# A change to a kernel

A Trainium2 kernel in Tile for eight cores. Each change is traced through the code before it is run; then its result is given, and at the end why.

## The inputs

From the reference program:

~~~python
kernel_name = 'mk_xattn_ffn_d1_seqx_r8_09ea27'
~~~

The reference program's inputs, by name, type and shape, before any split over the cores:

~~~text
x: bfloat16 [16, 64, 256]
ctx_2048: bfloat16 [16, 64, 256]
L0_xattn_w: bfloat16 [256]
L0_xattn_u: bfloat16 [256]
L0_ffn_gate_w: bfloat16 [256, 32]
L0_ffn_w_gate: bfloat16 [32, 256, 96]
L0_ffn_w_up: bfloat16 [32, 256, 96]
L0_ffn_w_down: bfloat16 [32, 96, 256]
~~~

## The kernel

This version passes the check below.

~~~python
import concourse.bass as bass
from concourse import mybir
from concourse.libnrt import PhysicalAddress, get_dma_mask_from_physical, logical_to_physical_core_id
ALU = mybir.AluOpType
AF = mybir.ActivationFunctionType
ENG = mybir.EngineType
F32 = mybir.dt.float32
BF16 = mybir.dt.bfloat16
GROUP = [list(range(8))]
RMAX = 40.0
BANKS = {"g": 2, "u": 3, "misc": 1, "x2": 1, "o": 1}
def input_shard_spec():
    cores = ("core_a", "core_b", "hbm")
    s = (cores, None, None)
    return {"x": s, "ctx_2048": s, "L0_ffn_w_gate": s, "L0_ffn_w_up": s}
def kernel(tc, ins, outs):
    nc = tc.nc
    out = outs[0]
    with tc.sbuf_pool(name="sb", bufs=1) as sb, tc.psum_pool(name="ps", bufs=1) as ps:
        wh = [sb.tile([128, 8, 8, 96], BF16, name=f"wh{i}") for i in range(2)]
        every = sb.tile([128, 8, 32], BF16, name="every")
        allr = sb.tile([128, 8, 256], BF16, name="allr")
        with tc.manual_schedule(engines={ENG.PE, ENG.Activation, ENG.DVE, ENG.Pool, ENG.SP}):
            with tc.collective(replica_groups=GROUP, shared_outs=[wh[0][:], wh[1][:], every[:], allr[:]],
                               sems=6) as cc:
                body(tc, nc, ins, out, sb, ps, cc, wh, every, allr)
def body(tc, nc, ins, out, sb, ps, cc, wh, every, allr):
    def S(shape, dt, name):
        return sb.tile(shape, dt, name=name)
    def P(shape, dt, name, tag="misc"):
        return ps.tile(shape, dt, name=name, tag=tag, bufs=BANKS[tag])
    V, A_, G, T, SP = nc.vector, nc.scalar, nc.gpsimd, nc.tensor, nc.sync
    x_sb = S([128, 256], BF16, "x_sb")
    ctx_sb = S([128, 256], BF16, "ctx_sb")
    w_sb = S([128, 2], BF16, "w_sb")
    u_sb = S([128, 2], BF16, "u_sb")
    gw = S([128, 2, 32], BF16, "gw")
    ws = [S([128, 8, 96], BF16, f"ws{i}") for i in range(2)]
    wd = [S([128, 6, 256], BF16, f"wd{i}") for i in range(4)]
    def load_shard(eng, src, gu, h):
        eng.dma_start(out=ws[h][:, 4 * gu:4 * gu + 4, :],
                      in_=ins[src][2 * h:2 * h + 2, :, :].rearrange("e (k p) i -> p (e k) i", k=2))
    def load_down(eng, e):
        eng.dma_start(out=wd[e][:].rearrange("p j c -> p (j c)"),
                      in_=ins["L0_ffn_w_down"][:, :, :].rearrange("(r e) (q j) c -> e r q (j c)", r=8, q=16)[e])
    SP.dma_start(out=x_sb[:], in_=ins["x"][:, :, :].rearrange("b t c -> (b t) c"))
    load_shard(A_, "L0_ffn_w_gate", 0, 0)
    load_shard(A_, "L0_ffn_w_up", 1, 0)
    A_.preload_act_table_set("natural_log_exp_and_others")
    SP.dma_start(out=w_sb[:], in_=ins["L0_xattn_w"][:].rearrange("(j p) -> p j", j=2))
    SP.dma_start(out=ctx_sb[:], in_=ins["ctx_2048"][:, :, :].rearrange("b t c -> (b t) c"))
    load_shard(SP, "L0_ffn_w_gate", 0, 1)
    SP.dma_start(out=u_sb[:], in_=ins["L0_xattn_u"][:].rearrange("(j p) -> p j", j=2))
    load_shard(SP, "L0_ffn_w_up", 1, 1)
    SP.dma_start(out=gw[:], in_=ins["L0_ffn_gate_w"][:, :].rearrange("(j p) e -> p j e", j=2))
    z = S([128, 256], BF16, "z")
    idf = S([128, 128], F32, "idf")
    idb = S([128, 128], BF16, "idb")
    nid = S([128, 128], BF16, "nid")
    sut = S([128, 128], BF16, "sut")
    one = S([128, 128], BF16, "one")
    before = S([128, 12], BF16, "before")
    delta = S([128, 32], BF16, "delta")
    pick = S([128, 2, 32], BF16, "pick")
    cnt = S([128, 2], BF16, "cnt")
    V.memset(z[:], 0.0)
    G.memset(idf[:], 1.0)
    G.affine_select(out=idf[:], in_=idf[:], compare_op=ALU.is_equal, fill=0.0, base=0,
                    pattern=[[-1, 128]], channel_multiplier=1)
    V.tensor_copy(idb[:], idf[:])
    V.tensor_scalar(out=nid[:], in0=idf[:], scalar1=-1.0, scalar2=None, op0=ALU.mult)
    Wt, O, SS, PQ = [], [], [], []
    for j in range(2):
        Wt.append(S([128, 2, 64], F32, f"Wt{j}"))
        O.append(S([128, 128], F32, f"O{j}"))
        t = S([128, 2, 64], F32, f"SS{j}")
        G.memset(t[:, :, 0:1], 1e30)
        SS.append(t)
        t = S([128, 2, 130], BF16, f"PQ{j}")
        G.memset(t[:, :, 0:2], 0.0)
        PQ.append(t)
    G.memset(one[:], 1.0)
    G.affine_select(out=sut[:], in_=one[:], compare_op=ALU.is_gt, fill=0.0, base=0,
                    pattern=[[1, 128]], channel_multiplier=-1)
    for j in range(2):
        G.tensor_copy(Wt[j][:], w_sb[:, j:j + 1].unsqueeze(2).to_broadcast([128, 2, 64]))
        G.memset(Wt[j][:, :, 0:1], -1e38)
    uw = S([128, 2], F32, "uw")
    ruw = S([128, 2], F32, "ruw")
    sems = cc.sems
    def share(h):
        inc = cc.remote_dma_broadcast_einops(
            wh[h][:], ws[h][:], remote_sem=sems[h],
            repeat="R p a f -> S p a R f")
        cc.wait_inc(sems[h], inc, acquire=[wh[h][:]])
    share(0)
    G.tensor_tensor(out=uw[:], in0=u_sb[:], in1=w_sb[:], op=ALU.add)
    G.tensor_scalar(out=ruw[:], in0=uw[:], scalar1=-1.0, scalar2=RMAX, op0=ALU.mult, op1=ALU.add)
    dum = P([128, 256], F32, "dum", tag="u")
    def warm(n, after=None):
        lhsT = z[:, 0:128] if after is None else after
        for _ in range(n):
            T.matmul(dum[:], lhsT=lhsT, rhs=z[:], start=True, stop=True)
    class LN:
        def __init__(self, src, tag, dt=F32):
            self.src, self.tag = src, tag
            self.st = S([128, 2, 6], F32, "st" + tag)
            self.mv = S([128, 2], F32, "mv" + tag)
            self.ln = S([128, 1], F32, "ln" + tag)
            self.rstd = S([128, 1], dt, "rs" + tag)
        def stats(self, parts=None, keep=None):
            parts = parts or [self.src]
            for i, part in enumerate(parts):
                V.bn_stats(self.st[:, i, :], part)
                if keep is not None:
                    A_.copy(keep[:, 128 * i:128 * i + 128], part)
            V.bn_aggr(self.mv[:], self.st[:, 0:len(parts), :])
            A_.activation(self.ln[:], self.mv[:, 1:2], AF.Ln, bias=1e-5, scale=1.0)
            A_.activation(self.rstd[:], self.ln[:], AF.Exp, bias=0.0, scale=-0.5)
        def centre(self, dst, src):
            V.tensor_scalar(out=dst, in0=src, scalar1=self.mv[:, 0:1], scalar2=None, op0=ALU.subtract)
    cols = [slice(0, 128), slice(128, 256)]
    cols_o = [slice(0, 160), slice(160, 208), slice(208, 256)]
    cols_b = slice(160, 256)
    ln1 = LN(x_sb[:], "1")
    ln1.stats()
    kc = S([128, 256], F32, "kc")
    ln1.centre(kc[:], x_sb[:])
    kn = S([128, 256], F32, "kn")
    kps = [P([128, 128], F32, f"kps{j}", tag="u") for j in range(2)]
    for j in range(2):
        V.tensor_scalar(out=kn[:, cols[j]], in0=kc[:, cols[j]], scalar1=ln1.rstd[:], scalar2=None, op0=ALU.mult)
        T.transpose(kps[j][:], kn[:, cols[j]], idf[:])
    vps = P([128, 2, 128], BF16, "vps", tag="g")
    vT = S([128, 2, 128], BF16, "vT")
    for j in range(2):
        T.transpose(vps[:, j, :], ctx_sb[:, cols[j]], idb[:])
    x2p = [P([128, 128], F32, "x2p0", tag="x2"), P([128, 128], F32, "x2p1", tag="o")]
    for j in range(2):
        T.matmul(x2p[j][:], lhsT=idb[:], rhs=x_sb[:, cols[j]], start=True, stop=False)
        T.matmul(x2p[j][:], lhsT=idb[:], rhs=ctx_sb[:, cols[j]], start=False, stop=False)
    def btv(ap):
        return ap.rearrange("p (b t) -> p b t", b=2)
    B = [S([128, 2, 128], F32, f"B{j}") for j in range(2)]
    D = [S([128, 128], F32, f"D{j}") for j in range(2)]
    C = [S([128, 2, 128], BF16, f"C{j}") for j in range(2)]
    E = [S([128, 128], BF16, f"E{j}") for j in range(2)]
    V2 = [S([128, 128], BF16, f"V2{j}") for j in range(2)]
    QV = [S([128, 128], BF16, f"QV{j}") for j in range(2)]
    N = [S([128, 128], BF16, f"N{j}") for j in range(2)]
    M = [S([128, 128], BF16, f"M{j}") for j in range(2)]
    L = [S([128, 128], F32, f"L{j}") for j in range(2)]
    R = [S([128, 128], BF16, f"R{j}") for j in range(2)]
    Y = [S([128, 128], BF16, f"Y{j}") for j in range(2)]
    def scan_o(j):
        V.tensor_tensor_scan(out=O[j][:], data0=Wt[j][:].rearrange("p b t -> p (b t)"), data1=kps[j][:],
                             initial=-1e38, op0=ALU.add, op1=ALU.max)
    def gap(j):
        V.scalar_tensor_tensor(out=SS[j][:, :, 1:64], in0=btv(kps[j][:])[:, :, 1:64], scalar=w_sb[:, j:j + 1],
                               in1=btv(O[j][:])[:, :, 0:63], op0=ALU.subtract, op1=ALU.subtract)
    def args(j):
        s = SS[j][:].rearrange("p b t -> p (b t)")
        V.tensor_scalar(out=B[j][:, 1, :], in0=s, scalar1=0.0, scalar2=None, op0=ALU.min)
        V.tensor_scalar(out=B[j][:, 0, :], in0=s, scalar1=-1.0, scalar2=0.0, op0=ALU.mult, op1=ALU.min)
    def arg_v(j):
        V.tensor_scalar(out=D[j][:], in0=SS[j][:].rearrange("p b t -> p (b t)"), scalar1=uw[:, j:j + 1],
                        scalar2=RMAX, op0=ALU.add, op1=ALU.min)
    def exp_v(j):
        A_.activation(E[j][:], D[j][:], AF.Exp, bias=0.0, scale=1.0)
    def exp_w(j):
        A_.activation(C[j][:], B[j][:], AF.Exp, bias=0.0, scale=1.0)
        G.tensor_tensor(out=V2[j][:], in0=C[j][:, 1, :], in1=vT[:, j, :], op=ALU.mult)
    def arg_u(j):
        A_.activation(D[j][:], SS[j][:].rearrange("p b t -> p (b t)"), AF.Relu, bias=ruw[:, j:j + 1], scale=-1.0)
    def exp_u(j):
        A_.activation(E[j][:], D[j][:], AF.Exp, bias=RMAX, scale=-1.0)
    def scan_q(j):
        V.tensor_tensor_scan(out=PQ[j][:, 1, 2:130], data0=C[j][:, 0, :], data1=C[j][:, 1, :],
                             initial=0.0, op0=ALU.mult, op1=ALU.add)
    def scan_p(j):
        V.tensor_tensor_scan(out=PQ[j][:, 0, 2:130], data0=C[j][:, 0, :], data1=V2[j][:],
                             initial=0.0, op0=ALU.mult, op1=ALU.add)
    def qv(j):
        G.tensor_tensor(out=QV[j][:], in0=PQ[j][:, 1, 1:129], in1=vT[:, j, :], op=ALU.mult)
    def den(j, eng):
        eng.tensor_tensor(out=M[j][:], in0=PQ[j][:, 1, 1:129], in1=E[j][:], op=ALU.add)
    def rden():
        for j in range(2):
            A_.activation(L[j][:], M[j][:], AF.Ln, bias=0.0, scale=1.0)
        for j in range(2):
            A_.activation(R[j][:], L[j][:], AF.Exp, bias=0.0, scale=-1.0)
    def fin(j):
        V.tensor_tensor(out=Y[j][:], in0=PQ[j][:, 0, 1:129], in1=R[j][:], op=ALU.mult)
        T.matmul(x2p[j][:], lhsT=Y[j][:], rhs=idb[:], start=False, stop=False)
        V.tensor_tensor(out=N[j][:], in0=QV[j][:], in1=R[j][:], op=ALU.mult)
        T.matmul(x2p[j][:], lhsT=N[j][:], rhs=nid[:], start=False, stop=True)
    scan_o(0)
    scan_o(1)
    gap(0)
    gap(1)
    args(0)
    args(1)
    arg_v(1)
    A_.copy(vT[:], vps[:])
    arg_u(0)
    exp_w(0)
    exp_w(1)
    exp_u(0)
    exp_v(1)
    scan_q(0)
    qv(0)
    scan_q(1)
    den(0, V)
    den(1, V)
    rden()
    scan_p(0)
    qv(1)
    share(1)
    scan_p(1)
    fin(0)
    fin(1)
    pid = G.partition_id()
    G.memset(before[:], 0.0)
    for b in range(4):
        blk = slice(32 * b, 32 * b + 32)
        G.memset(before[blk, 5 + b:12], 1.0)
        G.tensor_copy(delta[blk, :], idb[blk, blk])
    for h in range(2):
        G.tensor_tensor(out=pick[:, h, :], in0=delta[:],
                        in1=before[:, bass.ds(pid + (4 - 4 * h), 1)].to_broadcast([128, 32]), op=ALU.mult)
    xc = S([128, 256], BF16, "xc")
    x2 = S([128, 256], F32, "x2")
    ln2 = LN(None, "2")
    ln2.stats([x2p[0][:], x2p[1][:]], x2)
    warm(7)
    ln2.centre(xc[:], x2[:])
    dg = S([128, 128], BF16, "dg")
    V.tensor_scalar(out=dg[:], in0=idb[:], scalar1=ln2.rstd[:], scalar2=None, op0=ALU.mult)
    hps = [P([128, 128], F32, f"hps{j}", tag=t) for j, t in enumerate(("g", "misc"))]
    hT = S([128, 2, 128], BF16, "hT")
    for j in range(2):
        T.matmul(hps[j][:], lhsT=xc[:, cols[j]], rhs=dg[:], start=True, stop=True)
    warm(2)
    V.tensor_copy(hT[:, 0, :], hps[0][:])
    A_.copy(hT[:, 1, :], hps[1][:])
    A_.preload_act_table_set("silu_and_others")
    m8 = S([128, 8], F32, "m8")
    rep = S([128, 32], F32, "rep")
    mask = S([128, 32], BF16, "mask")
    nm = S([128, 1], F32, "nm")
    th = S([128, 32], F32, "th")
    ex = S([128, 32], F32, "ex")
    rd = S([128, 32], F32, "rd")
    em = S([128, 32], F32, "em")
    sm = S([128, 1], F32, "sm")
    rs = S([128, 1], F32, "rs")
    logits = []
    def route_tokens():
        logits.append(P([128, 32], F32, "lps"))
        lps = logits[0]
        for j in range(2):
            T.matmul(lps[:], lhsT=hT[:, j, :], rhs=gw[:, j, :], start=(j == 0), stop=(j == 1))
        V.tensor_copy(wd[0][:, 0, 0:1], lps[:, 0:1])
        load_down(SP, 0)
        V.max(m8[:], lps[:])
        for e in range(1, 4):
            G.tensor_copy(wd[e][:, 0, 0:1], m8[:, 0:1])
            load_down(SP, e)
        V.match_replace(rep[:], m8[:], lps[:], -3e38)
        V.tensor_tensor(out=mask[:], in0=rep[:], in1=lps[:], op=ALU.not_equal)
        V.tensor_scalar(out=nm[:], in0=m8[:, 0:1], scalar1=-0.5, scalar2=None, op0=ALU.mult)
        inc = cc.remote_dma_broadcast_einops(every[:], mask[:], remote_sem=sems[2], repeat="R p f -> S p R f")
        cc.wait_inc(sems[2], inc, acquire=[every[:]])
    def weights_a():
        A_.activation(th[:], logits[0][:], AF.Tanh, bias=nm[:], scale=0.5)
        V.tensor_scalar(out=rd[:], in0=th[:], scalar1=-1.0, scalar2=1.0, op0=ALU.mult, op1=ALU.add)
        mult(0, 0, 1)
        V.reciprocal(rd[:], rd[:])
        mult(0, 1, 2)
    def weights_b():
        V.scalar_tensor_tensor(out=ex[:], in0=th[:], scalar=1.0, in1=rd[:], op0=ALU.add, op1=ALU.mult)
        mult(0, 2, 3)
        V.scalar_tensor_tensor(out=em[:], in0=ex[:], scalar=1.0, in1=mask[:], op0=ALU.mult, op1=ALU.mult,
                               accum_out=sm[:])
        mult(0, 3, 4)
    acts = {}
    groups = []
    def gate_up(g, hooks={}, pre=None):
        gp = P([128, 4, 128], F32, "gp", tag="g")
        up = P([128, 4, 128], F32, "up", tag="u")
        for gu, dst in ((0, gp), (1, up)):
            for q in range(4):
                if (gu, q) in hooks:
                    hooks[gu, q]()
                e, jj = divmod(4 * g + q, 6)
                for k in range(2):
                    wap = wh[e // 2][:, 4 * gu + 2 * (e % 2) + k, :, :].rearrange("p r f -> p (r f)")[:, jj::6]
                    T.matmul(dst[:, q, :], lhsT=wap, rhs=hT[:, k, :], start=(k == 0), stop=(k == 1))
        sg = sb.tile([128, 4, 128], BF16, name="sg", bufs=6)
        if pre:
            pre()
        A_.activation(sg[:], gp[:], AF.Silu)
        groups.append((sg, up))
    def fetch(g):
        uc = sb.tile([128, 4, 128], BF16, name="uc", bufs=3)
        A_.copy(uc[:], groups[g][1][:])
        groups[g] = (groups[g][0], uc)
    def mult(g, lo=0, hi=4):
        sg, up = groups[g]
        a0 = acts[g] if lo else sb.tile([128, 4, 128], BF16, name="a0", bufs=6)
        V.tensor_tensor(out=a0[:, lo:hi], in0=sg[:, lo:hi], in1=up[:, lo:hi], op=ALU.mult)
        acts[g] = a0
    a_s = {}
    ops = [P([128, cols_o[c].stop - cols_o[c].start], F32, f"ops{c}", tag=t) for c, t in enumerate(("o", "x2", "misc"))]
    def scale(g, eng, lo=0, hi=4):
        src = acts[g] if g in acts else groups[g][0]
        a = a_s[g] if lo else sb.tile([128, 4, 128], BF16, name="a", bufs=8)
        e, jj = divmod(4 * g, 6)
        if jj + 4 > 6:
            sh = [128, 2, 2, 128]
            eng.tensor_tensor(out=a[:].rearrange("p (e j) t -> p e j t", e=2),
                              in0=src[:].rearrange("p (e j) t -> p e j t", e=2),
                              in1=cB[:, e:e + 2, :].unsqueeze(2).to_broadcast(sh), op=ALU.mult)
        else:
            eng.tensor_tensor(out=a[:, lo:hi], in0=src[:, lo:hi],
                              in1=cB[:, e, :].unsqueeze(1).to_broadcast([128, hi - lo, 128]), op=ALU.mult)
        if g in acts:
            a_s[g] = a
        else:
            groups[g] = (a, groups[g][1])
    order = list(range(12)) + [16, 17, 12, 13, 14, 15, 18, 19, 20, 21, 22, 23]
    def down(c, lo=0, hi=24):
        for n in order[lo:hi]:
            e, jj = divmod(n, 6)
            T.matmul(ops[c][:], lhsT=a_s[n // 4][:, n % 4, :], rhs=wd[e][:, jj, cols_o[c]], start=(n == order[0]),
                     stop=(n == order[-1]))
    cw = S([128, 4, 8, 16], BF16, "cw")
    cwe = S([128, 4, 8], BF16, "cwe")
    cB = S([128, 4, 128], BF16, "cB")
    place = []
    def counts():
        place.append(P([128, 64], F32, "place"))
        for h in range(2):
            T.matmul(place[0][:, 32 + h:33 + h], lhsT=every[:, 4 * h:4 * h + 4, :].rearrange("p r e -> p (r e)"),
                     rhs=one[:, 0:1], start=True, stop=True)
        V.tensor_copy(cnt[:], place[0][:, 32:34])
    def places():
        pps = place[0][:, 0:32]
        T.matmul(pps, lhsT=sut[:], rhs=mask[:], start=True, stop=False)
        for h in range(2):
            T.matmul(pps, lhsT=cnt[:, h:h + 1].to_broadcast([128, 128]), rhs=pick[:, h, :], start=False, stop=(h == 1))
    def spots():
        pps = place[0][:, 0:32]
        V.scalar_tensor_tensor(out=cwe[:], in0=pps.rearrange("p (r e) -> p e r", r=8), scalar=512.0,
                               in1=em[:].rearrange("p (r e) -> p e r", r=8), op0=ALU.is_lt, op1=ALU.mult)
        V.tensor_copy(cw[:].rearrange("p e r q -> p (e r) q"),
                      cwe[:].rearrange("p e r -> p (e r)").unsqueeze(2).to_broadcast([128, 32, 16]))
    cps = []
    def spread():
        cps.append(P([128, 4, 128], F32, "cps"))
        for e in range(4):
            T.matmul(cps[0][:, e, :], lhsT=cw[:, e].rearrange("p r q -> p (r q)"), rhs=idb[:], start=True, stop=True)
    def cast():
        for i in range(2):
            A_.copy(cB[:, 2 * i:2 * i + 2, :], cps[0][:, 2 * i:2 * i + 2, :])
        scale(2, G)
        scale(3, G)
        V.reciprocal(rs[:], sm[:])
        scale(0, V)
    gate_up(0, {(1, 0): route_tokens})
    weights_a()
    gate_up(1)
    fetch(1)
    gate_up(2, {(1, 1): counts})
    weights_b()
    fetch(2)
    gate_up(3, {(0, 1): places})
    spots()
    mult(1)
    mult(2)
    mult(3)
    gate_up(4, {(0, 2): spread}, cast)
    fetch(4)
    scale(4, V)
    scale(1, V)
    mult(4)
    gate_up(5)
    fetch(5)
    scale(5, V)
    mult(5)
    for g in (4, 5):
        a_s[g] = acts[g]
    res = S([128, 256], BF16, "res")
    def finish(c):
        V.scalar_tensor_tensor(out=res[:, cols_o[c]], in0=ops[c][:], scalar=rs[:], in1=x2[:, cols_o[c]],
                               op0=ALU.mult, op1=ALU.add)
    down(0, 0, 18)
    down(1, 0, 4)
    down(0, 18, 24)
    finish(0)
    down(1, 4, 24)
    finish(1)
    down(2)
    finish(2)
    rows = out[:, :, :].rearrange("(r b) t c -> (b t) r c", r=8)
    def route(arm, rank):
        chip = arm.logical - arm.logical % 8
        me = logical_to_physical_core_id(chip + rank, 0)
        root = logical_to_physical_core_id(chip, 0)
        return PhysicalAddress.from_phys(root), get_dma_mask_from_physical(me, root)
    for arm in tc.SwitchCoreId([ENG.Pool, ENG.SP], n=128):
        rank = arm.logical % 8
        inc = cc.remote_dma_broadcast_einops(allr[:, :, cols_o[0]], res[:, cols_o[0]], remote_sem=sems[4],
                                             repeat="R p f -> S p R f")
        if rank == 0:
            SP.dma_start(out=rows[:, 0, :], in_=res[:])
            cc.wait_inc(sems[4], inc, acquire=[allr[:]])
            for sem, lo, hi in ((3, 1, 4), (5, 4, 8)):
                total = sum(route(arm, r)[1].bit_count() for r in range(lo, hi))
                cc.wait_inc(sems[sem], total, acquire=[allr[:, lo:hi, :]])
                SP.dma_start(out=rows[:, lo:hi, :], in_=allr[:, lo:hi, :])
        else:
            root, mask = route(arm, rank)
            cc.remote_dma(allr[:, rank, cols_b], res[:, cols_b], remote_sem=sems[3 if rank < 4 else 5], pid=root.pnc,
                          routing_id=root.rid, dma_engine_mask=mask)
            cc.wait_inc(sems[4], inc, acquire=[allr[:]])
~~~

## The check

Each version is built for the chip and then run in the instruction-level simulator with its race detector on. The run must end, and the outputs must be finite and agree with the reference within bounds. A version can fail by a data race, a semaphore race, a deadlock, NaN or inf, wrong values, a read of memory that it has not written, or a refusal by the build. The simulator fills memory that was never written with NaN and refuses most reads of bytes that still belong to an earlier tile. Tile gives a tile its slot at its first write; tiles of one tag take their slots in the order in which the code first writes them, while other ready work may be reordered; a deadlock over slots is found when the kernel is built.

## Change 1, to the kernel above

~~~diff
--- before.py
+++ after.py
@@ -69,16 +69,17 @@
                     pattern=[[-1, 128]], channel_multiplier=1)
     V.tensor_copy(idb[:], idf[:])
     V.tensor_scalar(out=nid[:], in0=idf[:], scalar1=-1.0, scalar2=None, op0=ALU.mult)
-    Wt, O, SS, PQ = [], [], [], []
+    Wt, O, B, C, PQ = [], [], [], [], []
     for j in range(2):
         Wt.append(S([128, 2, 64], F32, f"Wt{j}"))
         O.append(S([128, 128], F32, f"O{j}"))
-        t = S([128, 2, 64], F32, f"SS{j}")
-        G.memset(t[:, :, 0:1], 1e30)
-        SS.append(t)
-        t = S([128, 2, 130], BF16, f"PQ{j}")
-        G.memset(t[:, :, 0:2], 0.0)
-        PQ.append(t)
+        t = S([128, 2, 2, 64], F32, f"B{j}")
+        G.memset(t[:, 0, :, 0:1], -1e30)
+        B.append(t)
+        t = S([128, 3, 130], BF16, f"C{j}")
+        G.memset(t[:, 1:3, 0:2], 0.0)
+        C.append(t)
+        PQ.append(S([128, 2, 128], BF16, f"PQ{j}"))
     G.memset(one[:], 1.0)
     G.affine_select(out=sut[:], in_=one[:], compare_op=ALU.is_gt, fill=0.0, base=0,
                     pattern=[[1, 128]], channel_multiplier=-1)
@@ -86,7 +87,6 @@
         G.tensor_copy(Wt[j][:], w_sb[:, j:j + 1].unsqueeze(2).to_broadcast([128, 2, 64]))
         G.memset(Wt[j][:, :, 0:1], -1e38)
     uw = S([128, 2], F32, "uw")
-    ruw = S([128, 2], F32, "ruw")
     sems = cc.sems
     def share(h):
         inc = cc.remote_dma_broadcast_einops(
@@ -95,7 +95,6 @@
         cc.wait_inc(sems[h], inc, acquire=[wh[h][:]])
     share(0)
     G.tensor_tensor(out=uw[:], in0=u_sb[:], in1=w_sb[:], op=ALU.add)
-    G.tensor_scalar(out=ruw[:], in0=uw[:], scalar1=-1.0, scalar2=RMAX, op0=ALU.mult, op1=ALU.add)
     dum = P([128, 256], F32, "dum", tag="u")
     def warm(n, after=None):
         lhsT = z[:, 0:128] if after is None else after
@@ -141,11 +140,8 @@
         T.matmul(x2p[j][:], lhsT=idb[:], rhs=ctx_sb[:, cols[j]], start=False, stop=False)
     def btv(ap):
         return ap.rearrange("p (b t) -> p b t", b=2)
-    B = [S([128, 2, 128], F32, f"B{j}") for j in range(2)]
     D = [S([128, 128], F32, f"D{j}") for j in range(2)]
-    C = [S([128, 2, 128], BF16, f"C{j}") for j in range(2)]
     E = [S([128, 128], BF16, f"E{j}") for j in range(2)]
-    V2 = [S([128, 128], BF16, f"V2{j}") for j in range(2)]
     QV = [S([128, 128], BF16, f"QV{j}") for j in range(2)]
     N = [S([128, 128], BF16, f"N{j}") for j in range(2)]
     M = [S([128, 128], BF16, f"M{j}") for j in range(2)]
@@ -155,63 +151,55 @@
     def scan_o(j):
         V.tensor_tensor_scan(out=O[j][:], data0=Wt[j][:].rearrange("p b t -> p (b t)"), data1=kps[j][:],
                              initial=-1e38, op0=ALU.add, op1=ALU.max)
-    def gap(j):
-        V.scalar_tensor_tensor(out=SS[j][:, :, 1:64], in0=btv(kps[j][:])[:, :, 1:64], scalar=w_sb[:, j:j + 1],
-                               in1=btv(O[j][:])[:, :, 0:63], op0=ALU.subtract, op1=ALU.subtract)
     def args(j):
-        s = SS[j][:].rearrange("p b t -> p (b t)")
-        V.tensor_scalar(out=B[j][:, 1, :], in0=s, scalar1=0.0, scalar2=None, op0=ALU.min)
-        V.tensor_scalar(out=B[j][:, 0, :], in0=s, scalar1=-1.0, scalar2=0.0, op0=ALU.mult, op1=ALU.min)
-    def arg_v(j):
-        V.tensor_scalar(out=D[j][:], in0=SS[j][:].rearrange("p b t -> p (b t)"), scalar1=uw[:, j:j + 1],
+        V.scalar_tensor_tensor(out=B[j][:, 0, :, 1:64], in0=btv(O[j][:])[:, :, 0:63], scalar=w_sb[:, j:j + 1],
+                               in1=btv(O[j][:])[:, :, 1:64], op0=ALU.add, op1=ALU.subtract)
+        V.tensor_tensor(out=B[j][:, 1].rearrange("p b t -> p (b t)"), in0=kps[j][:], in1=O[j][:], op=ALU.subtract)
+    def arg_e(j):
+        V.tensor_scalar(out=D[j][:], in0=B[j][:, 1].rearrange("p b t -> p (b t)"), scalar1=uw[:, j:j + 1],
                         scalar2=RMAX, op0=ALU.add, op1=ALU.min)
-    def exp_v(j):
+    def exp_e(j):
         A_.activation(E[j][:], D[j][:], AF.Exp, bias=0.0, scale=1.0)
     def exp_w(j):
-        A_.activation(C[j][:], B[j][:], AF.Exp, bias=0.0, scale=1.0)
-        G.tensor_tensor(out=V2[j][:], in0=C[j][:, 1, :], in1=vT[:, j, :], op=ALU.mult)
-    def arg_u(j):
-        A_.activation(D[j][:], SS[j][:].rearrange("p b t -> p (b t)"), AF.Relu, bias=ruw[:, j:j + 1], scale=-1.0)
-    def exp_u(j):
-        A_.activation(E[j][:], D[j][:], AF.Exp, bias=RMAX, scale=-1.0)
+        A_.activation(C[j][:, 0:2, 2:130], B[j][:].rearrange("p a b t -> p a (b t)"), AF.Exp, bias=0.0, scale=1.0)
+        G.tensor_tensor(out=C[j][:, 2, 2:130], in0=C[j][:, 1, 2:130], in1=vT[:, j, :], op=ALU.mult)
+    def scan(j, i):
+        V.tensor_tensor_scan(out=PQ[j][:, i, :], data0=C[j][:, 2 - i, 1:129], data1=C[j][:, 0, 2:130],
+                             initial=0.0, op0=ALU.add, op1=ALU.mult)
     def scan_q(j):
-        V.tensor_tensor_scan(out=PQ[j][:, 1, 2:130], data0=C[j][:, 0, :], data1=C[j][:, 1, :],
-                             initial=0.0, op0=ALU.mult, op1=ALU.add)
+        scan(j, 1)
     def scan_p(j):
-        V.tensor_tensor_scan(out=PQ[j][:, 0, 2:130], data0=C[j][:, 0, :], data1=V2[j][:],
-                             initial=0.0, op0=ALU.mult, op1=ALU.add)
+        scan(j, 0)
     def qv(j):
-        G.tensor_tensor(out=QV[j][:], in0=PQ[j][:, 1, 1:129], in1=vT[:, j, :], op=ALU.mult)
-    def den(j, eng):
-        eng.tensor_tensor(out=M[j][:], in0=PQ[j][:, 1, 1:129], in1=E[j][:], op=ALU.add)
+        G.tensor_tensor(out=QV[j][:], in0=PQ[j][:, 1, :], in1=vT[:, j, :], op=ALU.mult)
+    def den(j):
+        V.tensor_tensor(out=M[j][:], in0=PQ[j][:, 1, :], in1=E[j][:], op=ALU.add)
     def rden():
         for j in range(2):
             A_.activation(L[j][:], M[j][:], AF.Ln, bias=0.0, scale=1.0)
         for j in range(2):
             A_.activation(R[j][:], L[j][:], AF.Exp, bias=0.0, scale=-1.0)
     def fin(j):
-        V.tensor_tensor(out=Y[j][:], in0=PQ[j][:, 0, 1:129], in1=R[j][:], op=ALU.mult)
+        V.tensor_tensor(out=Y[j][:], in0=PQ[j][:, 0, :], in1=R[j][:], op=ALU.mult)
         T.matmul(x2p[j][:], lhsT=Y[j][:], rhs=idb[:], start=False, stop=False)
         V.tensor_tensor(out=N[j][:], in0=QV[j][:], in1=R[j][:], op=ALU.mult)
         T.matmul(x2p[j][:], lhsT=N[j][:], rhs=nid[:], start=False, stop=True)
     scan_o(0)
     scan_o(1)
-    gap(0)
-    gap(1)
     args(0)
     args(1)
-    arg_v(1)
+    arg_e(0)
+    arg_e(1)
     A_.copy(vT[:], vps[:])
-    arg_u(0)
     exp_w(0)
     exp_w(1)
-    exp_u(0)
-    exp_v(1)
+    exp_e(0)
+    exp_e(1)
     scan_q(0)
     qv(0)
     scan_q(1)
-    den(0, V)
-    den(1, V)
+    den(0)
+    den(1)
     rden()
     scan_p(0)
     qv(1)
~~~

### Trace

1. Hunks in the diff's order.
 (a) Setup lists: `SS` goes. `B` becomes `S([128, 2, 2, 64], F32)` with `G.memset(t[:, 0, :, 0:1], -1e30)`. `C` becomes `S([128, 3, 130], BF16)` with `G.memset(t[:, 1:3, 0:2], 0.0)`. `PQ` shrinks to `[128, 2, 128]` with no memset.
 (b) `ruw` and its GpSimd `tensor_scalar` go.
 (c) The later definitions of `B`, `C` and `V2` go.
 (d) `gap`, `arg_v`, `arg_u`, `exp_v`, `exp_u` go. `args`, `arg_e`, `exp_e`, `exp_w`, `scan`, `qv`, `den`, `fin` are new or reindexed.
 (e) The call list follows. No semaphore, pool tag or collective line changes.

2. Names. Are any removed names still read? `SS`, `V2`, `ruw`, `gap` and the old `arg_*`/`exp_*` helpers have no remaining use: `exp_e(0)`, `exp_e(1)`, `arg_e(0)`, `arg_e(1)`, `den(0)`, `den(1)` match the new definitions. `B` and `C` are bound in the setup lists and no later line rebinds them. `btv` is still defined ahead of its use in `args`. `uw` keeps its writer, `G.tensor_tensor(out=uw[:], ...)`. The names close.

3. The maximum scan is unchanged: O_t = max(w + O_{t-1}, k_t), because `op0=ALU.add, op1=ALU.max` with `data0=Wt`, `data1=kps`. At t=0 of either batch Wt is -1e38, so O_0 = k_0. For flat index 0 the sum is -2e38, still finite in fp32.

4. New `args`, first line: `out=B[j][:, 0, :, 1:64]`, `in0` O at 0:63, `in1` O at 1:64, all `[128, 2, 63]`. It computes (O_{t-1} + w) - O_t for t=1..63 of each batch. The old value was min(-(k_t - w - O_{t-1}), 0). If k_t wins, both give O_{t-1}+w-k_t; otherwise both give 0 up to rounding. Column t=0 of each batch holds the memset's -1e30, equal to the old min(-1e30, 0).
 Second line: k_t - O_t over all 128 columns; old min(s, 0) is the same quantity. At t=0 it is 0, as the old min(1e30, 0) was. Every element of `B[j]` therefore has a writer: two columns of half 0 from GpSimd, 126 from VectorE, and half 1 from VectorE.

5. Operand legality in `args`. The second line has one PSUM input (`kps[j]`) and one SBUF input, and the Trainium skill's PSUM page permits at most one tensor input from PSUM on VectorE. The first has two SBUF inputs, both starting at partition 0, so the different-quadrant hang of the Trainium skill's VectorE page does not arise. `w_sb` as a bf16 pointer scalar is readable at its own dtype. GpSimd touches only SBUF in the changed lines. Closed.

6. `exp_w`: input `B[j][:].rearrange("p a b t -> p a (b t)")` is `[128, 2, 128]`, since b has step 64 and t step 1, so they merge. Output `C[j][:, 0:2, 2:130]` is `[128, 2, 128]` with row step 130. Shapes agree. Row 0 then holds f_t = exp(O_{t-1}+w-O_t), row 1 holds e_t = exp(k_t-O_t). GpSimd writes row 2, columns 2:130, with e_t·v_t from `vT`, copied earlier on ScalarE. exp(-1e30) is 0, so f is 0 at flat 0 and 64.

7. Are all scan inputs written? `data0=C[j][:, 2 - i, 1:129]`: i=1 reads row 1, i=0 reads row 2. Column 1 comes from the memset of rows 1 and 2, columns 2..128 from the Exp or the GpSimd product. `data1=C[j][:, 0, 2:130]` is entirely from the Exp. Row 0 columns 0:2 are never written, and no line reads them. The bf16 start at column 1 is element-aligned, which is the SBUF rule. No NaN fill is reached.

8. What does the new scan compute? The form (data0 op0 state) op1 data1 is fixed by `scan_o`, so the state is G_t = (e_{t-1} + G_{t-1})·f_t.
 Trip 0: (0 + 0)·0 = 0. Trip 1: (e_0 + 0)·f_1 = f_1·Q_0, with Q_0 = 1.
 Trip 2: (e_1 + f_1 Q_0)·f_2 = f_2·Q_1. In general G_t = f_t·Q_{t-1}.
 Trip 64: f=0, so G=0; batch 0 does not leak into batch 1.
 Trip 127: data0 is column 128, e_126, and G_127 = f_127·Q_126. The old read `PQ[..., 1:129]` supplied Q_{t-1}; the new value is scaled by f_t. Does the denominator follow that scaling?

9. Old E_t was exp(min(u + k_t - O_{t-1}, 40)), because s + uw = k_t - O_{t-1} + u. Multiplied by f_t this is exp(u + w + k_t - O_t). New `arg_e` forms `B[j][:, 1]` + `uw`, i.e. k_t - O_t + u + w, capped at 40, and `exp_e` exponentiates it. So M_t, P_t and Q_t all carry the same factor f_t, and P·R and Q·v·R keep their values. At t=0 the old correction was divided by e^40; the new one is exactly 0 with M = exp(uw). In batch 1 the first token's old leaked P_63 was suppressed by e^-40, and is now zero. The scale question closes on the factor common to `den` and `fin`.

10. Can M reach 0 and make Ln infinite? When k_t = O_t, E = exp(uw), not below the exponential of the summed parameters. When O_{t-1}+w wins, f=1 and G_t = Q_{t-1}, which is about 1 or more because every step has e or f equal to 1. M vanishes only for `uw` below roughly -87, which `setup_float32` is unlikely to draw but whose values are not printed. The cap of 40 still guards the top, so E stays within bf16 range.

11. Precision. C, E, PQ, M and R are bf16 as before. The new tiles add no extra rounding stage: the scan has one output rounding, and `QV` and `Y` are products as before. Scaled values of order one or less replace e^40-sized ones, so relative error is not enlarged.

12. Ordering and cycles. VectorE: scan_o, `args`, `arg_e`, `scan_q(0)`, `scan_q(1)`, `den`. ScalarE: vT copy, exp_w 0/1, exp_e 0/1, then Ln/Exp. GpSimd: the memsets at the top, product 0, product 1, `qv(0)`, later `qv(1)`. ScalarE waits on VectorE's `args`/`arg_e`, issued ahead of the scans; `scan_q(0)` waits on exp_w(0) and, if dependencies cover whole tiles, on product 0. `qv(0)` waits on `scan_q(0)` and stands after both products. All edges point forward, so no loop appears. The GpSimd memsets of `B` and `C` are tracked cross-engine writes of those tiles, made before any reader.

13. PSUM slots. `kps0`/`kps1` of tag "u" were last read in `gap`; now in `args`, both before `warm(7)` and the first `up`. The order of first writes in tag "u" does not change. `x2p` groups keep their start/stop flags: `fin` still issues the same two accumulating matmuls per half.

14. Space falls: `SS`, `V2`, `ruw` leave, and the `C` growth (512 to 780 bytes each) is smaller than the removed `SS` (512) plus `V2` (256) per half. Nothing to sum.

15. Weighing. The riskiest new access is the shifted read `C[j][:, 2 - i, 1:129]`; `G.memset(t[:, 1:3, 0:2], 0.0)` closes it for initialisation, and the f_t factor shared by PQ and E closes it for value. The residue is the unseen range of `uw` and any builder limit on the add-then-multiply scan. The forecast is that the change is an exact rescaling and passes.

Verdict before the run: it passes the check (chance of passing: 93 in 100).

### Result

The version passed the check.

## Why change 1 passed

A near version produced NaN or inf:

~~~text
concourse.bass_interp.WorkerFailure: Worker process crashed during simulation: 1 (exit code 1), 2 (exit code 1), 4 (exit code 1), 6 (exit code 1), 7 (exit code 1), 8 (exit code 1)
Worker 1 raised bass_rust.NonfiniteError: dt.float32@D0_195_set:[[128, 128], [1, 128]]_acted has 256 nonfinite elements, 1.5625%
(The other workers' errors are in this exception's `raised`, and on stderr.)
~~~

From that version to this one (the hunks that bear on the fault; 5 others are left out):

~~~diff
--- before.py
+++ after.py
@@ -8,5 +8,5 @@
 BF16 = mybir.dt.bfloat16
 GROUP = [list(range(8))]
-EMAX = 2.0 ** 58
+RMAX = 40.0
 BANKS = {"g": 2, "u": 3, "misc": 1, "x2": 1, "o": 1}
 def input_shard_spec():
@@ -158,23 +157,22 @@
         V.tensor_tensor(out=B[j][:, 1].rearrange("p b t -> p (b t)"), in0=kps[j][:], in1=O[j][:], op=ALU.subtract)
     def arg_e(j):
-        V.scalar_tensor_tensor(out=D[j][:], in0=B[j][:, 1].rearrange("p b t -> p (b t)"), scalar=uw[:, j:j + 1],
-                               in1=B[j][:, 0].rearrange("p b t -> p (b t)"), op0=ALU.add, op1=ALU.subtract)
+        V.tensor_scalar(out=D[j][:], in0=B[j][:, 1].rearrange("p b t -> p (b t)"), scalar1=uw[:, j:j + 1],
+                        scalar2=RMAX, op0=ALU.add, op1=ALU.min)
     def exp_e(j):
         A_.activation(E[j][:], D[j][:], AF.Exp, bias=0.0, scale=1.0)
     def exp_w(j):
-        A_.activation(C[j][:].rearrange("p a n -> p (a n)"), B[j][:].rearrange("p a b t -> p (a b t)"), AF.Exp,
-                      bias=0.0, scale=1.0)
-        G.tensor_tensor(out=V2[j][:], in0=C[j][:, 1, :], in1=vT[:, j, :], op=ALU.mult)
+        A_.activation(C[j][:, 0:2, 2:130], B[j][:].rearrange("p a b t -> p a (b t)"), AF.Exp, bias=0.0, scale=1.0)
+        G.tensor_tensor(out=C[j][:, 2, 2:130], in0=C[j][:, 1, 2:130], in1=vT[:, j, :], op=ALU.mult)
+    def scan(j, i):
+        V.tensor_tensor_scan(out=PQ[j][:, i, :], data0=C[j][:, 2 - i, 1:129], data1=C[j][:, 0, 2:130],
+                             initial=0.0, op0=ALU.add, op1=ALU.mult)
     def scan_q(j):
-        V.tensor_tensor_scan(out=PQ[j][:, 1, 2:130], data0=C[j][:, 0, :], data1=C[j][:, 1, :],
-                             initial=0.0, op0=ALU.mult, op1=ALU.add)
+        scan(j, 1)
     def scan_p(j):
-        V.tensor_tensor_scan(out=PQ[j][:, 0, 2:130], data0=C[j][:, 0, :], data1=V2[j][:],
-                             initial=0.0, op0=ALU.mult, op1=ALU.add)
+        scan(j, 0)
     def qv(j):
-        G.tensor_tensor(out=QV[j][:], in0=PQ[j][:, 1, 1:129], in1=vT[:, j, :], op=ALU.mult)
-    def den(j, eng):
-        eng.scalar_tensor_tensor(out=M[j][:], in0=E[j][:], scalar=EMAX, in1=PQ[j][:, 1, 1:129], op0=ALU.min,
-                                 op1=ALU.add)
+        G.tensor_tensor(out=QV[j][:], in0=PQ[j][:, 1, :], in1=vT[:, j, :], op=ALU.mult)
+    def den(j):
+        V.tensor_tensor(out=M[j][:], in0=PQ[j][:, 1, :], in1=E[j][:], op=ALU.add)
     def rden():
         for j in range(2):
~~~

The easiest place to break is t=0 of each batch. There `G.memset(t[:, 0, :, 0:1], -1e30)` puts a sentinel in half 0 of `B[j]`, so that f becomes exp(-1e30) = 0 and cuts the scan between batches. The sentinel may enter an Exp only with its negative sign.

The near version's `arg_e` subtracted `B[j][:, 0]` from `B[j][:, 1]` plus `uw`, which gives about +1e30 at those columns. Its Exp overflows, and the limit `EMAX` in `den` came after that Exp. The message fits: it names a [128, 128] float32 access of `D0` with `_acted`, and 256 nonfinite elements are 128 partitions times 2 batch-start columns, 1.5625% of 16384. The deciding rule comes from the message: an activation result that is not finite stops the run, even if a later min would bound it.

This version forms `D[j]` from half 1 and `uw` only. At t=0 half 1 is k - O = 0, so the argument is `uw`, and elsewhere k - O is at most 0; `scalar2=RMAX` with `op1=ALU.min` also caps it before the Exp. Dropping half 0 stays correct because the new scan yields f_t·Q_{t-1} and f_t·P_{t-1}. For t > 0 numerator and denominator carry the same f_t, which cancels up to rounding; at t=0 f_t is 0, so the scan values, and with them the correction, are 0.

The trace in hindsight. The forecast was right. Steps 8 and 9 decided it: (data0 + state)·data1 gives f_t·Q_{t-1}, and `arg_e` carries the same factor, with `uw` alone at t=0. Step 11 is false in "Scaled values of order one or less replace e^40-sized ones": with w = 0 and equal keys every e, and every f after t=0, is 1, so G_63 is 63, and of the old bf16 tiles only E, and M through it, reached e^40. Its claim that relative error is not enlarged is not shown either: G_t takes in the bf16-rounded f_t, a factor the old Q_{t-1} did not have, while E gets f_t inside its exponent and so does not share that rounding. For the same reason, and because the old cap of 40 acted before the scaling, step 9's "keep their values" and step 15's "exact rescaling" hold only up to rounding and where that cap was not reached; the pass shows that the difference stays within the bounds. Step 10 rested on a guess about the drawn `uw`; step 15 left builder limits on the add-then-multiply scan open. The pass settles both for these inputs in the build and simulator; chip behaviour was not run.

To carry over. When a scan or softmax is rescaled, follow each sentinel such as -1e30 with its sign into every Exp that reads it; a clamp after the Exp does not prevent an infinite result in the Exp itself.
